# A change to a kernel

A Trainium2 kernel in raw Bass for eight cores. Each change is traced through the code before it is run; then its result is given, and at the end why.

## The inputs

From the reference program:

~~~python
kernel_name = 'mk_xattn_ffn_d2_seqx_r8_2bdd24'
~~~

The reference program's inputs, by name, type and shape, before any split over the cores:

~~~text
x: float32 [4, 256, 256]
ctx_1024: float32 [4, 256, 128]
mask_BxS2_bf1: bool [4, 256]
L0_xattn_Wq: float32 [256, 2048]
L0_xattn_Wk: float32 [128, 1024]
L0_xattn_Wv: float32 [128, 1024]
L0_xattn_Wo: float32 [2048, 256]
L0_ffn_gate_w: float32 [8, 256]
L0_ffn_w_gate: float32 [8, 256, 176]
L0_ffn_w_up: float32 [8, 256, 176]
L0_ffn_w_down: float32 [8, 176, 256]
L0_ffn_shgate_w: float32 [256]
L0_ffn_shw_gate: float32 [256, 352]
L0_ffn_shw_up: float32 [256, 352]
L0_ffn_shw_down: float32 [352, 256]
L1_xattn_in_proj_w: float32 [256, 128]
L1_xattn_conv_w: float32 [256, 1, 4]
L1_xattn_conv_b: float32 [256]
L1_xattn_x_proj_w: float32 [40, 256]
L1_xattn_dt_proj_w: float32 [256, 8]
L1_xattn_dt_proj_b: float32 [256]
L1_xattn_A_log: float32 [256, 16]
L1_xattn_D: float32 [256]
L1_ffn_gate_w: float32 [256, 768]
L1_ffn_up_w: float32 [256, 768]
L1_ffn_down_w: float32 [768, 256]
L1_ffn_gate_scale: float32 [768]
L1_ffn_up_scale: float32 [768]
L1_ffn_down_scale: float32 [256]
~~~

## The kernel

This version passes the check below. Parts that the changes do not touch are left out, as marked.

~~~python
from contextlib import ExitStack
import concourse.bass as bass
from concourse import mybir
F32 = mybir.dt.float32
BF16 = mybir.dt.bfloat16
U8 = mybir.dt.uint8
I32 = mybir.dt.int32
ALU = mybir.AluOpType
ACT = mybir.ActivationFunctionType
AX = mybir.AxisListType
P = 128
CORES = 8
B, T, D = 4, 256, 256
C = 128
HEADS, G = 16, 8
DB = D // P
ST = T // P
TB = T // P
OWN, OTHER = 0, 1
E, HE, HS = 8, 176, 352
CH = 2 * HE
CHUNKS = (E * HE + HS) // CH
CB = -(-CH // P)
CH_LAST = CH - (CB - 1) * P
DOWN_AT = 2 * DB * CH
# ... lines 26 to 29 left out
ROUND = 768
ROUNDS = 3 * PART1 // ROUND
NS, RANK, TAPS = 16, 8, 4
XP = RANK + 2 * NS
ET = 2
PAIRS = NS // 2
BC = 4
BC_TURNS = 2
EPS = 1e-5
MASKED = 1e30
LOG1P = [0.9999999705406568, -0.49999501516786626, 0.3331927134249427, -0.2484436989243044, 0.19111431080478863,
         -0.13674769705383674, 0.07836166801762622, -0.02958850739253811, 0.005253457797007794]
SMALL = [
# ... lines 43 to 46 left out
EARLY = 4
SMALL_AT = {}
SMALL_COLS = 0
# ... lines 50 to 52 left out
ROUNDS_ATT = G + 2
PAIR_IN_ROUND = (None, None, 0, 1, 2, 3, 4, 5, 6, None)
LAST_PAIR_AT_ITEM = 1
FILLS = 8
FILL_BANK = (3, 4, 5, 6, 7, 5, 6, 7)
LATE = 1
SHARED = CHUNKS - 1
CHUNK_ORDER = (SHARED, 0, 1, 2, 3)
ITEMS = [(OTHER, k) for k in CHUNK_ORDER] + [(OWN, k) for k in CHUNK_ORDER]
ITEMS_OF = [[m for m, (tb, _) in enumerate(ITEMS) if tb == block] for block in (OWN, OTHER)]
ROUND_ORDER = (4, 5, 0, 1, 2, 3)
ROUND_STEPS = [(n, step) for n in ROUND_ORDER for step in range(4)]
ROUND_AT_ITEM = (2, 2, 4, 4, 4, 3, 3, 2, 0, 0)
assert sum(ROUND_AT_ITEM) == len(ROUND_STEPS)
ROUNDER = 1.5 * 2.0 ** 20
WARM = (4, 4, 1)
Z_OTHER_AT_ITEM = 8
def build_program(nc, x, ctx_t, ctx_seq, wkv, wq, wo, ffn0, ffn1, small, mask, down_scale, bc_rows, out):
    stack = ExitStack()
    with stack:
        def sb(name, shape, dt=F32):
            return stack.enter_context(nc.sbuf_tensor(name, shape, dt))
        def sem(name):
            return stack.enter_context(nc.semaphore(name))
        sm = sb("sm", [P, SMALL_COLS])
        xs = sb("xs", [P, TB, D])
        ctx = sb("ctx", [P, T])
        seq = sb("seq", [P, T])
# ... lines 81 to 90 left out
        PR = 2
        prob = sb("prob", [P, PR, 2, TB, T])
        ot = sb("ot", [P, G, 2, T])
        s_min = sb("s_min", [P, HEADS * TB])
        s_sum = sb("s_sum", [P, HEADS * TB])
        s_inv = sb("s_inv", [P, HEADS * TB])
        kt = sb("kt", [P, G, T])
        vv = sb("vv", [P, ST, G * P])
        pt = sb("pt", [P, 2, ST, 2, T])
        qt = sb("qt", [P, 2, 2, T])
        xn = sb("xn", [P, TB, D])
        bn = sb("bn", [P, TB, 6])
        mv = sb("mv", [P, TB, 2])
        rstd = sb("rstd", [P, TB])
        neg_half = sb("neg_half", [P, TB])
        half_ident = sb("half_ident", [P, P])
        xc_th = sb("xc_th", [P, 2, ET, T])
        xc, th = xc_th[:, 0, :, :], xc_th[:, 1, :, :]
        uu = sb("uu", [P, ET, T])
        dtt = sb("dtt", [P, ET, T])
        dtu = sb("dtu", [P, ET, T])
        da = sb("da", [P, 2, 2, ET, T])
        ring = sb("ring", [P, 2, 2, ET, T])
        ypair = sb("ypair", [P, 2, ET, P])
        ys = sb("ys", [P, ET, P])
        yz = sb("yz", [P, ET, P])
        xp_rows = sb("xp_rows", [XP, T])
        b_rows = sb("b_rows", [P, BC_TURNS * BC, T])
        c_rows = sb("c_rows", [P, BC_TURNS * BC, P])
        acoef = sb("acoef", [P, ET, NS])
        dhalf = sb("dhalf", [P, ET])
        lg = sb("lg", [P, 10])
        ex = sb("ex", [P, TB, 10])
        gt, eq = sb("gt", [P, E, E]), sb("eq", [P, E, E])
        rk = sb("rk", [P, E])
        r1 = sb("r1", [P, 1])
        cm = sb("cm", [P, TB, 10])
        gcoef, ucoef = sb("gcoef", [P, J1]), sb("ucoef", [P, J1])
        largest = sb("largest", [P, 2, ROUNDS])
        nan_flag = sb("nan_flag", [P, 1])
        HID, HT = 4, 2
        hid = prob[:, :, :, :, :].rearrange("p a h t n -> p (a h t n)")[:, 0:HID * CB * P].rearrange("p (k n) -> p k n", k=HID)
        kt_flat = kt[:, :, :].rearrange("p g t -> p (g t)")
        expo, nan_part = kt_flat[:, 0:ROUND], kt_flat[:, ROUND:2 * ROUND]
        hidt = pt[:, :, :, :, :].rearrange("p a s h t -> p (a s h t)")[:, 0:HT * CB * P].rearrange("p (k b t) -> p k b t", k=HT, b=CB)
        qt_flat = qt[:, :, :, :].rearrange("p a h t -> p (a h t)")
        x_left = qt_flat[:, 0:D].rearrange("p (d t) -> p d t", d=DB)
        x_parts = [qt_flat[:, D + i * P:D + (i + 1) * P].bitcast(BF16).rearrange("p (d t) -> p d t", d=DB) for i in range(3)]
        ring_flat = ring[:, :, :, :, :].rearrange("p a n e l -> p (a n e l)")
        hid1 = ring_flat[:, 0:HID1].rearrange("p (j n) -> p j n", j=J1)
        round16 = [raw1[k].bitcast(BF16) for k in range(2)]
        bank = [stack.enter_context(nc.psum_tensor(f"bank{i}", [P, 512], F32)) for i in range(8)]
        sums = [bank[1], bank[0]]
        misc = bank[1]
        tile1 = lambda n, j, count=1: bank[2 + 2 * (j // 2) + n][:, j % 2 * P:(j % 2 + count) * P]
        kt_fill = lambda i: kt[:, 2 * i:2 * i + 2, :].rearrange("p g t -> p (g t)")
        vv_fill = lambda i: vv[:, (i - 4) // 2, (i - 4) % 2 * 512:((i - 4) % 2 + 1) * 512]
        def small_(name):
            a, b = SMALL_AT[name]
            return sm[:, a:b]
        ident, in_w, xp_w, dt_w = (small_(n) for n in ("ident", "in_w", "xp_w", "dt_w"))
        conv_w, conv_b, dt_b, d_skip = (small_(n) for n in ("conv_w", "conv_b", "dt_b", "d_skip"))
        past_flag, route_w = small_("past_flag"), small_("route_w")
        early_in, small_in, seq_in, ctx_in, x_in, wk_in, wv_in, mask_in, dsc_in, wo_in = (
            sem(n) for n in ("early_in", "small_in", "seq_in", "ctx_in", "x_in", "wk_in", "wv_in", "mask_in", "dsc_in", "wo_in"))
        wq_in = [sem(f"wq_in{i}") for i in range(4)]
        w0_in = [sem(f"w0_in{k}") for k in range(CHUNKS)]
        ffn1_in = [sem(f"ffn1_in{i}") for i in range(3)]
        rows_out, out_done = sem("rows_out"), sem("out_done")
        bc_in = [sem(f"bc_in{i}") for i in range(NS // BC)]
        a_chain, v_chain, g_chain = sem("a_chain"), sem("v_chain"), sem("g_chain")
        mv_ready, rstd_ready, xn_ready, xt_filled, xt_ready = (
            sem(n) for n in ("mv_ready", "rstd_ready", "xn_ready", "xt_filled", "xt_ready"))
        in_filled, conv_done, pre_tanh, pre_u, xp_filled, xp_ready, dt_filled, dt_read, pre_e, dt_ready, a_exp, coef_ready = (
            sem(n) for n in ("in_filled", "conv_done", "pre_tanh", "pre_u", "xp_filled", "xp_ready", "dt_filled",
                             "dt_read", "pre_e", "dt_ready", "a_exp", "coef_ready"))
        da_zero, da_ready, dbu_ready, scanned, times_c, y_init, y_added, y_done, yz_ready, yt_filled = (
            sem(n) for n in ("da_zero", "da_ready", "dbu_ready", "scanned", "times_c", "y_init", "y_added", "y_done", "yz_ready", "yt_filled"))
        fill_done, fill_copied, mbias_ready, many_ready = (sem(n) for n in ("fill_done", "fill_copied", "mbias_ready", "many_ready"))
        q_filled, q_ready = sem("q_filled"), sem("q_ready")
        s_filled, s_masked, p_exp, p_norm, t_filled, pt_ready, v_filled, ot_ready = (
            sem(n) for n in ("s_filled", "s_masked", "p_exp", "p_norm", "t_filled", "pt_ready", "v_filled", "ot_ready"))
        o_summed = [sem("o_summed_own"), sem("o_summed_other")]
        half_ready, xs_kept, y_times_z = sem("half_ready"), sem("xs_kept"), sem("y_times_z")
        lg_filled, lg_copied, eq_ready, lg_ready, lg_exp, shared_exp, pad_zero = (
            sem(n) for n in ("lg_filled", "lg_copied", "eq_ready", "lg_ready", "lg_exp", "shared_exp", "pad_zero"))
        g_filled, u_filled, h_tanh, cm_ready, h_ready, ht_filled, ht_ready, d_done = (
            sem(n) for n in ("g_filled", "u_filled", "h_tanh", "cm_ready", "h_ready", "ht_filled", "ht_ready", "d_done"))
        nan_ready = sem("nan_ready")
        z_tanh, round_step, q1_ready, x_middle, x_low, down_by_row, down_by_column = (
            sem(n) for n in ("z_tanh", "round_step", "q1_ready", "x_middle", "x_low", "down_by_row", "down_by_column"))
        g1_filled, u1_filled, h1_tanh, h1_ready, d1_done, out_ready = (
            sem(n) for n in ("g1_filled", "u1_filled", "h1_tanh", "h1_ready", "d1_done", "out_ready"))
        LN_ATT, LN_MOE_OTHER, LN_MOE_OWN, LN_Z_OTHER, LN_Z_OWN, LN_FP8 = range(6)
        XT_ATT, XT_OTHER, XT_OWN, XT_FP8 = range(4)
        side = lambda tb: 1 if tb == OTHER else 2
        BOTH = (OWN, OTHER)
        block = stack.enter_context(nc.Block())
        @block.sync
        def _(sp):
# ... lines 191 to 193 left out
            sp.dma_start(wq_sb[:, 0, :, 0:4 * P], wq[0][:, :, 0:4 * P]).then_inc(wq_in[0], 16)
            sp.dma_start(mask_sb[:, :], mask.unsqueeze(0).to_broadcast([P, T])).then_inc(mask_in, 16)
            sp.dma_start(wkv_sb[:, G * P:], wkv[:, G * P:]).then_inc(wv_in, 16)
            sp.dma_start(wq_sb[:, 0, :, 4 * P:8 * P], wq[0][:, :, 4 * P:8 * P]).then_inc(wq_in[1], 16)
            def bc_load(k):
                n, turn = slice(k * BC, (k + 1) * BC), slice(k % BC_TURNS * BC, (k % BC_TURNS + 1) * BC)
                if k >= BC_TURNS:
                    sp.wait_ge(times_c, (k - BC_TURNS + 1) * BC // 2)
                sp.dma_start(b_rows[:, turn, :], bc_rows[n, :].unsqueeze(0).to_broadcast([P, BC, T])).then_inc(bc_in[k], 16)
                sp.dma_start(c_rows[:, turn, :], bc_rows[NS + k * BC:NS + (k + 1) * BC, T - P:T].unsqueeze(0)
                             .to_broadcast([P, BC, P])).then_inc(bc_in[k], 16)
            def w0_load(k):
                sp.dma_start(w0[k][:, :], ffn0[k]).then_inc(w0_in[k], 16)
# ... lines 207 to 216 left out
            for k in (2, 0, 1):
                sp.dma_start(raw1[k], ffn1[k]).then_inc(ffn1_in[k], 16)
            sp.dma_start(dscale[:, :], down_scale.unsqueeze(0).to_broadcast([P, D])).then_inc(dsc_in, 16)
            sp.wait_ge(fill_done, FILLS)
            w0_load(CHUNK_ORDER[-1])
# ... lines 222 to 227 left out
        def _(pe):
            mm, transpose = nc.tensor.matmul, nc.tensor.transpose
            def ln_transpose(n, target, blocks):
                pe.wait_ge(xn_ready, n + 1)
                for d in range(DB):
                    for i, tb in enumerate(blocks):
                        at = (d * len(blocks) + i) * P
                        last = transpose(target[:, at:at + P], xn[:, tb, d * P:(d + 1) * P], ident)
                last.then_inc(xt_filled, 1)
            def fill(i):
                b = bank[FILL_BANK[i]]
                if FILL_BANK[i] in FILL_BANK[:i]:
                    pe.wait_ge(fill_copied, max(j for j in range(i) if FILL_BANK[j] == FILL_BANK[i]) + 1)
                if i < 4:
                    for g in (2 * i, 2 * i + 1):
                        last = mm(b[:, g % 2 * T:(g % 2 + 1) * T], wkv_sb[:, g * P:(g + 1) * P], ctx[:, :], start=True, stop=True)
                else:
                    t, half = divmod(i - 4, 2)
                    last = mm(b[:, :], ctx[:, t * P:(t + 1) * P], wkv_sb[:, G * P + half * 512:G * P + (half + 1) * 512],
                              start=True, stop=True)
                last.then_inc(fill_done, 1)
            def keep_clock(n):
                for _ in range(n):
                    mm(bank[2][:, 0:P], half_ident[:, :], half_ident[:, :], start=True, stop=True)
            def dt_rows():
                pe.wait_ge(pre_u, ET)
                pe.wait_ge(small_in, 16)
                for e in range(ET):
                    last = mm(misc[0:XP, 0:T], xp_w[:, e * XP:(e + 1) * XP], uu[:, e, :], start=e == 0, stop=e == ET - 1)
                last.then_inc(xp_filled, 1)
            def dt_steps():
                pe.wait_ge(xp_ready, 1)
                for e in range(ET):
                    last = mm(misc[:, e * T:(e + 1) * T], dt_w[0:RANK, e * P:(e + 1) * P], xp_rows[0:RANK, :], start=True, stop=True)
                last.then_inc(dt_filled, 1)
            def queries(g):
                half, at = divmod(g, G // 2)
                pe.wait_ge(wq_in[g // 2], 16)
                if g == 0:
                    pe.wait_ge(xt_ready, XT_ATT + 1)
                else:
                    pe.wait_ge(q_ready, g)
                for h in range(2):
                    w = slice((2 * at + h) * P, (2 * at + h + 1) * P)
                    for d in range(DB):
                        last = mm(bank[2][:, h * T:(h + 1) * T], wq_sb[:, half, d, w], xnt[:, d, :], start=d == 0, stop=d == DB - 1)
                last.then_inc(q_filled, 1)
            def scores(g):
                pe.wait_ge(q_ready, g + 1)
                for h in range(2):
                    if g == 0:
                        pe.wait_ge(fill_copied, h + 1)
                    else:
                        pe.wait_ge(s_masked, 2 * (g - 1) + h + 1)
                    if g in (1, 2, 3) and h == 0:
                        pe.wait_ge(fill_copied, g // 2 * 2 + 2)
                    for tb in range(TB):
                        last = mm(bank[3 + h][:, tb * T:(tb + 1) * T], qt[:, g % 2, h, tb * P:(tb + 1) * P], kt[:, g, :], start=True, stop=True)
                    last.then_inc(s_filled, 1)
            def prob_transposes(g):
                for h in range(2):
                    if g == 0:
                        pe.wait_ge(fill_copied, 6 + h)
                    else:
                        pe.wait_ge(pt_ready, 2 * (g - 1) + h + 1)
                    pe.wait_ge(p_norm, 2 * g + h + 1)
                    for s in range(ST):
                        for tb in range(TB):
                            at = (s * TB + tb) * P
                            last = transpose(bank[5 + h][:, at:at + P], prob[:, g % PR, h, tb, s * P:(s + 1) * P], ident)
                    last.then_inc(t_filled, 1)
            def values(g):
                pe.wait_ge(pt_ready, 2 * (g + 1))
                if g:
                    pe.wait_ge(ot_ready, g)
                else:
                    pe.wait_ge(fill_copied, FILLS)
                for s in range(ST):
                    last = mm(bank[7][:, :], vv[:, s, g * P:(g + 1) * P], pt[:, g % 2, s, :, :].rearrange("p h t -> p (h t)"),
                              start=s == 0, stop=s == ST - 1)
                last.then_inc(v_filled, 1)
            def outputs(g, tb):
                pe.wait_ge(ot_ready, g + 1)
                if g == 0:
                    pe.wait_ge(wo_in, 16)
                    pe.wait_ge(dt_read, ET)
                for h in range(2):
                    last = mm(sums[tb][:, 0:D], ot[:, g, h, tb * P:(tb + 1) * P], wo_sb[:, 2 * g + h, :],
                              start=g == 0 and h == 0, stop=g == G - 1 and h == 1)
                last.then_inc(o_summed[tb], 1)
# ... lines 318 to 358 left out
            def tokens_of(tb):
                ln_transpose(LN_MOE_OTHER if tb == OTHER else LN_MOE_OWN, bank[6 if tb == OTHER else 7], (tb,))
            def logits_of(tb):
                pe.wait_ge(xt_ready, 1 + side(tb))
                for d in range(DB):
                    last = mm(sums[tb][:, 0:10], xnt[:, d, tb * P:(tb + 1) * P], route_w[:, d * 10:(d + 1) * 10], start=d == 0, stop=d == DB - 1)
                last.then_inc(lg_filled, 1)
            def gate_up(m):
                tb, k = ITEMS[m]
                pe.wait_ge(w0_in[k], 16)
                if m >= 2:
                    pe.wait_ge(h_ready, m - 1)
                for n, filled in enumerate((g_filled, u_filled)):
                    for d in range(DB):
                        at = (n * DB + d) * CH
                        last = mm(bank[2 + 2 * n + m % 2][:, 0:CH], xnt[:, d, tb * P:(tb + 1) * P], w0[k][:, at:at + CH],
                                  start=d == 0, stop=d == DB - 1)
                    last.then_inc(filled, 1)
            def hid_transposes(m):
                pe.wait_ge(h_ready, m + 1)
                if m >= 2:
                    pe.wait_ge(ht_ready, m - 1)
                if m == 0:
                    pe.wait_ge(pad_zero, 1)
                for n in range(CB):
                    last = transpose(bank[6 + m % 2][:, n * P:(n + 1) * P], hid[:, m % HID, n * P:(n + 1) * P], ident)
                last.then_inc(ht_filled, 1)
            def down(m):
                tb, k = ITEMS[m]
                pe.wait_ge(ht_ready, m + 1)
                if m == ITEMS_OF[tb][0]:
                    pe.wait_ge(lg_copied, side(tb))
                for n in range(CB):
                    rows = P if n < CB - 1 else CH_LAST
                    last = mm(sums[tb][:, 0:D], hidt[0:rows, m % HT, n, :], w0[k][0:rows, DOWN_AT + n * D:DOWN_AT + (n + 1) * D],
                              start=m == ITEMS_OF[tb][0] and n == 0, stop=m == ITEMS_OF[tb][-1] and n == CB - 1)
                last.then_inc(d_done, 1)
# ... lines 396 to 399 left out
            M = len(ITEMS)
# ... lines 401 to 428 left out
            pe.wait_ge(round_step, len(ROUND_STEPS))
            def hidden_part(pair, n, i):
                if i:
                    pe.wait_ge((x_middle, x_low)[i - 1], 1)
                for j in (2 * pair, 2 * pair + 1):
                    for d in range(DB):
                        at = 2 * d * ROUND + j * P
                        last = mm(tile1(n, j), round16[n][:, at:at + P], x_parts[i][:, d, :],
                                  start=i == 0 and d == 0 and j % 2 == 0, stop=i == 2 and d == DB - 1 and j % 2 == 1)
                if i == 2:
                    last.then_inc((g1_filled, u1_filled)[n], 1)
            pe.wait_ge(xt_ready, XT_FP8 + 1)
            for pair in range(2):
                for n in range(2):
                    hidden_part(pair, n, 0)
            for pair in range(J1 // 2):
                for n in range(2):
                    for i in range(0 if pair == 2 else 1, 3):
                        hidden_part(pair, n, i)
            pe.wait_ge(down_by_row, 2)
            for j in range(J1):
# ... lines 450 to 453 left out
        def _(act):
            chain = [0]
            def link(ins):
                chain[0] += 1
                ins.then_inc(a_chain, 1)
                act.wait_ge(a_chain, chain[0])
            def copy(dst, src, scale=1.0):
                return nc.scalar.activation(dst, src, ACT.Copy, scale=scale)
# ... lines 462 to 465 left out
            def fill_copy(i):
                act.wait_ge(fill_done, i + 1)
                if i < 4:
                    copy(kt_fill(i), bank[FILL_BANK[i]][:, :]).then_inc(fill_copied, 1)
                else:
                    if i == 4:
                        act.wait_ge(many_ready, 1)
                    copy(vv_fill(i), bank[FILL_BANK[i]][:, :], scale=mask_any[:, 0:1]).then_inc(fill_copied, 1)
            def q_copy(g):
                act.wait_ge(q_filled, g + 1)
                if g >= 2:
                    act.wait_ge(s_filled, 2 * (g - 1))
                copy(qt[:, g % 2, :, :].rearrange("p h t -> p (h t)"), bank[2][:, :]).then_inc(q_ready, 1)
            def softplus_parts():
                act.wait_ge(dt_filled, 1)
                for e in range(ET):
                    last = nc.scalar.activation(th[:, e, :], misc[:, e * T:(e + 1) * T], ACT.Abs, bias=dt_b[:, e:e + 1])
                link(last)
                nc.scalar.activation(dtt[:, :, :], th[:, :, :], ACT.Exp, scale=-1.0).then_inc(pre_e, 1)
                for e in range(ET):
                    nc.scalar.activation(xc[:, e, :], misc[:, e * T:(e + 1) * T], ACT.Relu, bias=dt_b[:, e:e + 1]).then_inc(dt_read, 1)
            def own_inputs():
                act.wait_ge(coef_ready, 1)
                for e in range(ET):
                    nc.scalar.activation(ys[:, e, :], uu[:, e, T - P:T], ACT.Copy, scale=dhalf[:, e:e + 1]).then_inc(y_init, 1)
            def decay(p, i):
                v = 2 * p + i
                if p == 0 and i == 0:
                    act.wait_ge(dt_ready, 1)
                    act.wait_ge(da_zero, 1)
                if p >= 2 and i == 0:
                    act.wait_ge(scanned, p - 1)
                for e in range(ET):
                    nc.scalar.activation(da[:, p % 2, i, e, 1:T], dtt[:, e, 1:T], ACT.Exp, scale=acoef[:, e, v:v + 1]).then_inc(da_ready, 1)
            def prob_exp(g, h):
                act.wait_ge(s_masked, 2 * g + h + 1)
                for tb in range(TB):
                    i = (2 * g + h) * TB + tb
                    p = prob[:, g % PR, h, tb, :]
                    last = nc.scalar.activation(p, p, ACT.Exp, bias=s_min[:, i:i + 1], scale=-1.0, accum_out=s_sum[:, i:i + 1])
                last.then_inc(p_exp, 1)
            def pt_copy(g):
                for h in range(2):
                    act.wait_ge(t_filled, 2 * g + h + 1)
                    if g >= 2 and h == 0:
                        act.wait_ge(v_filled, g - 1)
                    copy(pt[:, g % 2, :, h, :], bank[5 + h][:, :].rearrange("p (s t) -> p s t", s=ST)).then_inc(pt_ready, 1)
            def ot_copy(g):
                act.wait_ge(v_filled, g + 1)
                copy(ot[:, g, :, :].rearrange("p h t -> p (h t)"), bank[7][:, :]).then_inc(ot_ready, 1)
# ... lines 516 to 527 left out
            for r in range(ROUNDS_ATT):
                pair = PAIR_IN_ROUND[r + 1] if r + 1 < ROUNDS_ATT else PAIRS - 1
                if r < G:
                    prob_exp(r, 0)
# ... lines 532 to 541 left out
                if r == 0:
# ... lines 543 to 545 left out
                    own_inputs()
                if pair is not None:
                    decay(pair, 0)
                if r >= 2:
                    ot_copy(r - 2)
                if pair is not None:
                    decay(pair, 1)
                if 1 <= r <= G:
                    pt_copy(r - 1)
            def tokens_copy(tb):
                act.wait_ge(xt_filled, (XT_OTHER if tb == OTHER else XT_OWN) + 1)
                copy(xnt[:, :, tb * P:(tb + 1) * P], bank[6 if tb == OTHER else 7][:, 0:D].rearrange("p (d t) -> p d t", d=DB)).then_inc(xt_ready, 1)
            def logits_exp(tb):
                act.wait_ge(lg_filled, side(tb))
                nc.scalar.activation(ex[:, tb, E:E + 1], sums[tb][:, E:E + 1], ACT.Exp, scale=-1.0).then_inc(shared_exp, 1)
            def gate_exp(tb):
                act.wait_ge(lg_ready, side(tb))
                nc.scalar.activation(ex[:, tb, 0:E], lg[:, 0:E], ACT.Exp).then_inc(lg_exp, 1)
            def hid_tanh(m):
                act.wait_ge(g_filled, m + 1)
                if m == 0:
                    act.wait_ge(pad_zero, 1)
                if m >= HID:
                    act.wait_ge(ht_filled, m - HID + 1)
                nc.scalar.activation(hid[:, m % HID, 0:CH], bank[2 + m % 2][:, 0:CH], ACT.Tanh, scale=0.5).then_inc(h_tanh, 1)
            def hid_copy(m):
                act.wait_ge(ht_filled, m + 1)
                if m >= HT:
                    act.wait_ge(d_done, m - HT + 1)
                copy(hidt[:, m % HT, :, :].rearrange("p b t -> p (b t)"), bank[6 + m % 2][:, 0:CB * P]).then_inc(ht_ready, 1)
            def z_gate(tb, n):
                act.wait_ge(xn_ready, n + 1)
                nc.scalar.activation(yz[:, tb, :], xn[:, tb, 0:P], ACT.Tanh, scale=0.5).then_inc(z_tanh, 1)
            def scale_rows(half):
                act.wait_ge(down_by_column, half + 1)
                for j in range(half * J1 // 2, (half + 1) * J1 // 2):
                    w = raw1[2][:, j * D:(j + 1) * D]
                    last = nc.scalar.activation(w, w, ACT.Identity, scale=ucoef[:, j:j + 1])
                last.then_inc(down_by_row, 1)
# ... lines 585 to 610 left out
        def _(dve):
            v_ = nc.vector
            chain = [0]
            def link(ins):
                chain[0] += 1
                ins.then_inc(v_chain, 1)
                dve.wait_ge(v_chain, chain[0])
            def statistics(n, blocks, source=None):
                for tb in blocks:
                    last = v_.bn_stats(bn[:, tb, :], xs[:, tb, :] if source is None else source)
                link(last)
                for tb in blocks:
                    last = v_.bn_aggr(mv[:, tb, :], bn[:, tb, :])
                link(last)
                at = slice(blocks[0], blocks[-1] + 1)
                v_.tensor_scalar(rstd[:, at].unsqueeze(2), mv[:, at, 1:2], EPS, None, ALU.add).then_inc(mv_ready, 1)
            def normalise(n, blocks, columns=D):
                dve.wait_ge(rstd_ready, n + 1)
                for tb in blocks:
                    last = v_.tensor_scalar(xn[:, tb, 0:columns], xs[:, tb, 0:columns], mv[:, tb, 0:1], rstd[:, tb:tb + 1], ALU.subtract, ALU.mult)
                last.then_inc(xn_ready, 1)
            def conv(e):
                dve.wait_ge(in_filled, 1)
                w = conv_w[:, e * TAPS:(e + 1) * TAPS]
                i = misc[:, e * T:(e + 1) * T]
                link(v_.tensor_scalar(xc[:, e, :], i, w[:, TAPS - 1:TAPS], conv_b[:, e:e + 1], ALU.mult, ALU.add))
                for back in range(1, TAPS):
                    o = xc[:, e, back:T]
                    last = v_.scalar_tensor_tensor(o, i[:, 0:T - back], w[:, TAPS - 1 - back:TAPS - back], o, ALU.mult, ALU.add)
                    if back < TAPS - 1:
                        link(last)
                last.then_inc(conv_done, 1)
            def gated_inputs(e):
                dve.wait_ge(pre_tanh, e + 1)
                v_.scalar_tensor_tensor(uu[:, e, :], th[:, e, :], 1.0, xc[:, e, :], ALU.add, ALU.mult).then_inc(pre_u, 1)
            def coefficients():
                dve.wait_ge(a_exp, 1)
                v_.tensor_scalar(acoef[:, :, :], acoef[:, :, :], -1.0, None, ALU.mult)
                v_.tensor_scalar(gcoef[:, :], small_("g_scale"), -0.5, None, ALU.mult)
                v_.scalar_tensor_tensor(ucoef[:, :], small_("g_scale"), -0.5, small_("u_scale"), ALU.mult, ALU.mult)
                v_.tensor_scalar(half_ident[:, :], ident, 0.5, None, ALU.mult).then_inc(half_ready, 1)
                v_.tensor_scalar(dhalf[:, :], d_skip, 0.5, None, ALU.mult).then_inc(coef_ready, 1)
            def mask_parts():
                dve.wait_ge(mask_in, 16)
                v_.reduce_max(mask_any[:, :], mask_sb[:, :], AX.X).then_inc(many_ready, 1)
                v_.tensor_scalar(mask_bias[:, :], mask_sb[:, :], 1.0, MASKED, ALU.subtract, ALU.mult).then_inc(mbias_ready, 1)
            SOFTPLUS_AT = (0, 3, 6, len(LOG1P))
            def softplus(part):
                if part == 0:
                    dve.wait_ge(pre_e, 1)
                for c in LOG1P[::-1][SOFTPLUS_AT[part]:SOFTPLUS_AT[part + 1]]:
                    if c == LOG1P[-1]:
                        link(v_.tensor_scalar(dtu[:, :, :], dtt[:, :, :], c, None, ALU.mult))
                    else:
                        link(v_.scalar_tensor_tensor(dtu[:, :, :], dtu[:, :, :], c, dtt[:, :, :], ALU.add, ALU.mult))
            def steps_of_time():
                dve.wait_ge(dt_read, ET)
                link(v_.tensor_tensor(dtt[:, :, :], dtu[:, :, :], xc[:, :, :], ALU.add))
                v_.scalar_tensor_tensor(dtu[:, :, 0:T - P], dtt[:, :, 0:T - P], past_flag, uu[:, :, 0:T - P], ALU.mult, ALU.mult)
                v_.tensor_tensor(dtu[:, :, T - P:T], dtt[:, :, T - P:T], uu[:, :, T - P:T], ALU.mult).then_inc(dt_ready, 1)
            def times_b(p):
                if p == 0:
                    dve.wait_ge(dt_ready, 1)
                if 2 * p % BC == 0:
                    dve.wait_ge(bc_in[2 * p // BC], 32)
                if p >= 2:
                    dve.wait_ge(times_c, p - 1)
                if p >= 3:
                    dve.wait_ge(y_added, p - 2)
                at = 2 * p % (BC_TURNS * BC)
                v_.tensor_tensor(ring[:, p % 2, :, :, :], dtu[:, :, :].unsqueeze(1).to_broadcast([P, 2, ET, T]),
                                 b_rows[:, at:at + 2, :].unsqueeze(2).to_broadcast([P, 2, ET, T]), ALU.mult).then_inc(dbu_ready, 1)
            def scan(p):
                chained = ring[:, p % 2, :, :, :].rearrange("p n e l -> p (n e l)")
                dve.wait_ge(da_ready, 2 * ET * (p + 1))
                dve.wait_ge(dbu_ready, p + 1)
                v_.tensor_tensor_scan(chained, da[:, p % 2, :, :, :].rearrange("p n e l -> p (n e l)"), chained, 0.0,
                                      ALU.mult, ALU.add).then_inc(scanned, 1)
            def multiply_c(p):
                dve.wait_ge(scanned, p + 1)
                own = ring[:, p % 2, :, :, T - P:T]
                at = 2 * p % (BC_TURNS * BC)
                v_.tensor_tensor(own if p else ypair[:, :, :, :], own, c_rows[:, at:at + 2, :].unsqueeze(2).to_broadcast([P, 2, ET, P]),
                                 ALU.mult).then_inc(times_c, 1)
            def add_y(p):
                dve.wait_ge(times_c, p + 1)
                if p >= 2:
                    dve.wait_ge(y_added, p - 1)
                v_.tensor_tensor(ypair[:, :, :, :], ypair[:, :, :, :], ring[:, p % 2, :, :, T - P:T], ALU.add).then_inc(y_added, 1)
            def sum_y():
                dve.wait_ge(y_init, ET)
                dve.wait_ge(y_added, PAIRS - 1)
                link(v_.tensor_tensor(ys[:, :, :], ys[:, :, :], ypair[:, 0, :, :], ALU.add))
                v_.tensor_tensor(ys[:, :, :], ys[:, :, :], ypair[:, 1, :, :], ALU.add).then_inc(y_done, 1)
            def mask_scores(g):
                if g == 0:
                    dve.wait_ge(mbias_ready, 1)
                for h in range(2):
                    if g >= PR:
                        dve.wait_ge(t_filled, 2 * (g - PR) + h + 1)
                    dve.wait_ge(s_filled, 2 * g + h + 1)
                    for tb in range(TB):
                        i = (2 * g + h) * TB + tb
                        last = v_.tensor_tensor_reduce(
                            out=prob[:, g % PR, h, tb, :], in0=bank[3 + h][:, tb * T:(tb + 1) * T], in1=mask_bias[:, :],
                            scale=-(float(P) ** -0.5), scalar=3.0e38, op0=ALU.add, op1=ALU.min, accum_out=s_min[:, i:i + 1])
                    last.then_inc(s_masked, 1)
            def normalise_scores(g):
                i = 2 * TB * g
                dve.wait_ge(p_exp, 2 * (g + 1))
                link(v_.reciprocal(s_inv[:, i:i + 2 * TB], s_sum[:, i:i + 2 * TB]))
                for h in range(2):
                    for tb in range(TB):
                        n = i + h * TB + tb
                        p = prob[:, g % PR, h, tb, :]
                        last = v_.tensor_scalar(p, p, s_inv[:, n:n + 1], None, ALU.mult)
                    last.then_inc(p_norm, 1)
            def rounding(i):
                n, step = ROUND_STEPS[i]
                k, at = divmod(n * ROUND, PART1)
                w = raw1[k][:, at:at + ROUND]
                if step == 0:
                    dve.wait_ge(ffn1_in[k], 16)
                if i:
                    dve.wait_ge(round_step, i)
                if step == 0:
                    last = v_.tensor_scalar(expo.bitcast(I32), w.bitcast(I32), 0x7F800000, None, ALU.bitwise_and)
                elif step == 1:
                    last = v_.tensor_scalar(expo, expo, 2.0 ** -6, ROUNDER, ALU.max, ALU.mult)
                elif step == 2:
                    last = v_.tensor_tensor_reduce(out=w, in0=w, in1=expo, scale=1.0, scalar=0.0, op0=ALU.add, op1=ALU.max,
                                                   accum_out=largest[:, 0, n:n + 1])
                else:
                    rounded = round16[k][:, 2 * at:2 * at + ROUND] if k < 2 else w
                    last = v_.tensor_tensor_reduce(out=rounded, in0=expo, in1=w, scale=1.0, scalar=0.0, op0=ALU.subtract, op1=ALU.max,
                                                   accum_out=largest[:, 1, n:n + 1])
                last.then_inc(round_step, 1)
            def overflow_flag():
                dve.wait_ge(round_step, len(ROUND_STEPS))
                both = largest[:, :, 0:2 * PART1 // ROUND]
                link(v_.tensor_scalar(both[:, 0, :], both[:, 0, :], 256.0 * ROUNDER, None, ALU.subtract))
                link(v_.tensor_tensor(both[:, 0, :], both[:, 0, :], both[:, 1, :], ALU.max))
                link(v_.reduce_max(nan_flag[:, :], both[:, 0, :], AX.X))
                v_.tensor_scalar(nan_flag[:, :], nan_flag[:, :], 7.3e35, 0.0, ALU.mult, ALU.mult).then_inc(nan_ready, 1)
            def heads_sum(tb, n):
                dve.wait_ge(o_summed[tb], G)
                link(v_.tensor_tensor(xs[:, tb, :], xs[:, tb, :], sums[tb][:, 0:D], ALU.add))
                statistics(n, (tb,))
            dve.wait_ge(x_in, 16)
            statistics(LN_ATT, BOTH)
            mask_parts()
            normalise(LN_ATT, BOTH)
            dve.wait_ge(early_in, 16)
            conv(0)
            conv(1)
            gated_inputs(0)
            gated_inputs(1)
            for r in range(ROUNDS_ATT):
                pair = PAIR_IN_ROUND[r]
                if r < G:
                    mask_scores(r)
                if r == 0:
                    coefficients()
                    normalise_scores(0)
                    softplus(0)
                if r == 1:
                    softplus(1)
                    normalise_scores(1)
                    softplus(2)
                    steps_of_time()
                    times_b(0)
                if pair is not None:
                    scan(pair)
                if 2 <= r < G:
                    normalise_scores(r)
                if pair is not None:
                    if pair + 1 < PAIRS:
                        times_b(pair + 1)
                    multiply_c(pair)
                    if pair:
                        add_y(pair)
            heads_sum(OTHER, LN_MOE_OTHER)
            normalise(LN_MOE_OTHER, (OTHER,))
            heads_sum(OWN, LN_MOE_OWN)
            normalise(LN_MOE_OWN, (OWN,))
            def shared_gate(tb):
                dve.wait_ge(shared_exp, side(tb))
                e = ex[:, tb, E:E + 1]
                link(v_.tensor_scalar(e, e, 1.0, None, ALU.add))
                link(v_.reciprocal(e, e))
                v_.tensor_scalar(cm[:, tb, E:E + 1], e, 0.5, None, ALU.mult).then_inc(cm_ready, 1)
            def gates(tb):
                dve.wait_ge(lg_filled, side(tb))
                last = v_.tensor_copy(lg[:, :], sums[tb][:, 0:10])
                last.then_inc(lg_copied, 1)
                dve.wait_ge(lg_copied, side(tb))
                logits = lg[:, 0:E]
                a = logits.unsqueeze(1).to_broadcast([P, E, E])
                c = logits.unsqueeze(2).to_broadcast([P, E, E])
                v_.tensor_tensor(gt[:, :, :], a, c, ALU.is_gt)
                v_.tensor_tensor(eq[:, :, :], a, c, ALU.is_equal)
                link(v_.reduce_max(r1[:, :], logits, AX.X))
                eq_flat = eq[:, :, :].rearrange("p e j -> p (e j)")
                v_.tensor_tensor(eq_flat, eq_flat, small_("lower"), ALU.mult).then_inc(eq_ready, 1)
                v_.tensor_scalar(logits, logits, r1[:, 0:1], None, ALU.subtract).then_inc(lg_ready, 1)
                dve.wait_ge(eq_ready, side(tb))
                link(v_.tensor_tensor(gt[:, :, :], gt[:, :, :], eq[:, :, :], ALU.add))
                link(v_.reduce_sum(rk[:, :], gt[:, :, :], AX.X))
                link(v_.tensor_scalar(rk[:, :], rk[:, :], 1.5, None, ALU.is_lt))
                dve.wait_ge(lg_exp, side(tb))
                weights = ex[:, tb, 0:E]
                link(v_.tensor_tensor(weights, weights, rk[:, :], ALU.mult))
                link(v_.reduce_sum(r1[:, :], weights, AX.X))
                link(v_.reciprocal(r1[:, :], r1[:, :]))
                v_.tensor_scalar(cm[:, tb, 0:E], weights, r1[:, 0:1], 0.5, ALU.mult, ALU.mult).then_inc(cm_ready, 1)
            def hidden(m):
                tb, k = ITEMS[m]
                dve.wait_ge(h_tanh, m + 1)
                h = hid[:, m % HID, 0:CH]
                link(v_.scalar_tensor_tensor(h, h, 1.0, bank[2 + m % 2][:, 0:CH], ALU.add, ALU.mult))
                dve.wait_ge(u_filled, m + 1)
                dve.wait_ge(cm_ready, 2 * side(tb) - (k == SHARED))
                for e, lo, hi in [(2 * k, 0, HE), (2 * k + 1, HE, CH)] if k != SHARED else [(E, 0, CH)]:
                    last = v_.scalar_tensor_tensor(hid[:, m % HID, lo:hi], bank[4 + m % 2][:, lo:hi], cm[:, tb, e:e + 1],
                                                   hid[:, m % HID, lo:hi], ALU.mult, ALU.mult)
                last.then_inc(h_ready, 1)
            def keep_residual(n, source):
                statistics(n, (OWN,), source)
                v_.tensor_copy(xs[:, OWN, :], source).then_inc(xs_kept, 1)
                dve.wait_ge(xs_kept, 1 if n == LN_Z_OWN else 2)
            def residual(tb, n):
                dve.wait_ge(d_done, ITEMS_OF[tb][-1] + 1)
                if tb == OTHER:
                    link(v_.tensor_tensor(xs[:, tb, :], xs[:, tb, :], sums[tb][:, 0:D], ALU.add))
                    statistics(n, (tb,))
                else:
                    keep_residual(n, sums[OWN][:, 0:D])
            def multiply_y(tb):
                dve.wait_ge(y_done, 1)
                dve.wait_ge(xn_ready, (LN_Z_OTHER if tb == OTHER else LN_Z_OWN) + 1)
                v_.tensor_tensor(ys[:, tb, :], ys[:, tb, :], xn[:, tb, 0:P], ALU.mult).then_inc(y_times_z, 1)
            def gate_y(tb):
                g = yz[:, tb, :]
                dve.wait_ge(y_times_z, side(tb))
                dve.wait_ge(z_tanh, side(tb))
                v_.scalar_tensor_tensor(g, g, 1.0, ys[:, tb, :], ALU.add, ALU.mult).then_inc(yz_ready, 1)
            shared_gate(OTHER)
            gates(OTHER)
            for m in range(len(ITEMS)):
                hidden(m)
                if m == 2:
                    shared_gate(OWN)
                    gates(OWN)
                if m == LAST_PAIR_AT_ITEM:
                    scan(PAIRS - 1)
                    multiply_c(PAIRS - 1)
                    add_y(PAIRS - 1)
                    sum_y()
                for i in range(ROUND_AT_ITEM[m]):
                    rounding(sum(ROUND_AT_ITEM[:m]) + i)
                if m == Z_OTHER_AT_ITEM - 1:
                    overflow_flag()
                    residual(OTHER, LN_Z_OTHER)
                if m == Z_OTHER_AT_ITEM:
                    normalise(LN_Z_OTHER, (OTHER,), P)
                    multiply_y(OTHER)
                    gate_y(OTHER)
            residual(OWN, LN_Z_OWN)
            normalise(LN_Z_OWN, (OWN,), P)
            multiply_y(OWN)
            gate_y(OWN)
            dve.wait_ge(yt_filled, 1)
            keep_residual(LN_FP8, bank[0][:, 0:D])
            normalise(LN_FP8, (OWN,))
            dve.wait_ge(xt_ready, XT_FP8 + 1)
            link(v_.tensor_tensor(x_left, misc[:, 0:D].rearrange("p (d t) -> p d t", d=DB), x_parts[0], ALU.subtract))
            v_.tensor_copy(x_parts[1], x_left).then_inc(x_middle, 1)
            dve.wait_ge(x_middle, 1)
            v_.tensor_tensor(x_parts[2], x_left, x_parts[1], ALU.subtract).then_inc(x_low, 1)
            for j in range(0, J1, 2):
                dve.wait_ge(h1_tanh, j + 2)
                both = hid1[:, j:j + 2, :].rearrange("p j t -> p (j t)")
                link(v_.scalar_tensor_tensor(both, both, 1.0, tile1(0, j, 2), ALU.add, ALU.mult))
                dve.wait_ge(u1_filled, j // 2 + 1)
                v_.tensor_tensor(both, both, tile1(1, j, 2), ALU.mult).then_inc(h1_ready, 1)
# ... lines 896 to 898 left out
        def _(pool):
            gp = nc.gpsimd
            chain = [0]
            def link(ins):
                chain[0] += 1
                ins.then_inc(g_chain, 1)
                pool.wait_ge(g_chain, chain[0])
            link(gp.memset(neg_half[:, :], -0.5))
            gp.memset(da[:, :, :, :, 0:1], 0.0).then_inc(da_zero, 1)
            def inverse_root(n, first, last):
                pool.wait_ge(mv_ready, n + 1)
                r = rstd[:, first:last + 1]
                gp.tensor_tensor(r, r, neg_half[:, first:last + 1], ALU.pow).then_inc(rstd_ready, 1)
            def overflow(n):
                k, at = divmod(n * ROUND, PART1)
                w = raw1[k][:, at:at + ROUND]
                pool.wait_ge(round_step, ROUND_STEPS.index((n, 3)) + 1)
                if n != ROUND_ORDER[0]:
                    pool.wait_ge(q1_ready, ROUND_ORDER.index(n))
                link(gp.tensor_scalar(nan_part, w, 7.3e35, 0.0, ALU.mult, ALU.mult))
                gp.tensor_tensor(w, nan_part, w, ALU.add).then_inc(q1_ready, 1)
            def scale_down(half):
                if half == 0:
                    pool.wait_ge(dsc_in, 16)
                    pool.wait_ge(q1_ready, 2)
                w = raw1[2][:, half * PART1 // 2:(half + 1) * PART1 // 2].rearrange("p (j d) -> p j d", d=D)
                gp.tensor_tensor(w, w, dscale[:, :].unsqueeze(1).to_broadcast([P, J1 // 2, D]), ALU.mult).then_inc(down_by_column, 1)
            inverse_root(LN_ATT, OWN, OTHER)
            pool.wait_ge(t_filled, HEADS)
            gp.memset(hid[:, :, CH:CB * P], 0.0).then_inc(pad_zero, 1)
            inverse_root(LN_MOE_OTHER, OTHER, OTHER)
            inverse_root(LN_MOE_OWN, OWN, OWN)
            overflow(ROUND_ORDER[0])
            overflow(ROUND_ORDER[1])
            scale_down(0)
            scale_down(1)
            inverse_root(LN_Z_OTHER, OTHER, OTHER)
            inverse_root(LN_Z_OWN, OWN, OWN)
            inverse_root(LN_FP8, OWN, OWN)
def kernel(x, ctx_1024, mask_BxS2_bf1, L0_xattn_Wq, L0_xattn_Wk, L0_xattn_Wv, L0_xattn_Wo, L0_ffn_gate_w, L0_ffn_w_gate,
           L0_ffn_w_up, L0_ffn_w_down, L0_ffn_shgate_w, L0_ffn_shw_gate, L0_ffn_shw_up, L0_ffn_shw_down,
           L1_xattn_in_proj_w, L1_xattn_conv_w, L1_xattn_conv_b, L1_xattn_x_proj_w, L1_xattn_dt_proj_w,
           L1_xattn_dt_proj_b, L1_xattn_A_log, L1_xattn_D, L1_ffn_gate_w, L1_ffn_up_w, L1_ffn_down_w,
           L1_ffn_gate_scale, L1_ffn_up_scale, L1_ffn_down_scale):
    import concourse.bacc as bacc
    import numpy as np
    from concourse.bass_utils import run_bass_kernel_spmd
    f32 = np.float32
    def blocks(w):
        n = w.shape[0] // P
        return w.reshape(n, P, -1).transpose(1, 0, 2).reshape(P, -1)
    def swapped(w, half, axis):
        return np.roll(np.asarray(w), -P * half, axis=axis)
    wkv = np.concatenate([np.asarray(L0_xattn_Wk), np.asarray(L0_xattn_Wv)], axis=1)
    gate = np.concatenate([np.asarray(L0_ffn_w_gate).transpose(1, 0, 2).reshape(D, E * HE), np.asarray(L0_ffn_shw_gate)], axis=1)
    up = np.concatenate([np.asarray(L0_ffn_w_up).transpose(1, 0, 2).reshape(D, E * HE), np.asarray(L0_ffn_shw_up)], axis=1)
    down = np.concatenate([np.asarray(L0_ffn_w_down).reshape(E * HE, D), np.asarray(L0_ffn_shw_down)])
    down = np.concatenate([down.reshape(CHUNKS, CH, D), np.zeros((CHUNKS, CB * P - CH, D), f32)], axis=1)
    cut = lambda w: w.reshape(DB, P, CHUNKS, CH).transpose(2, 1, 0, 3).reshape(CHUNKS, P, DB * CH)
# ... lines 958 to 960 left out
    route[:, E] = np.asarray(L0_ffn_shgate_w)
    lower = np.broadcast_to((np.arange(E)[None, :] < np.arange(E)[:, None]).astype(f32).reshape(1, E * E), (P, E * E))
    xp_scale = np.full((P, 1), 0.5, f32)
    xp_scale[RANK:RANK + NS] = 0.25
    def weights(half):
        own = lambda w, axis=0: swapped(w, half, axis)
        dt_w[:RANK] = own(L1_xattn_dt_proj_w).T
        parts = {
            "ident": np.eye(P, dtype=f32), "in_w": own(L1_xattn_in_proj_w).T, "xp_w": blocks(own(np.asarray(L1_xattn_x_proj_w).T)), "dt_w": dt_w,
            "a_log": blocks(own(L1_xattn_A_log)), "conv_w": blocks(own(np.asarray(L1_xattn_conv_w).reshape(ET * P, TAPS))),
            "conv_b": blocks(own(L1_xattn_conv_b)[:, None]), "dt_b": blocks(own(L1_xattn_dt_proj_b)[:, None]),
            "d_skip": blocks(own(L1_xattn_D)[:, None]), "g_scale": blocks(np.asarray(L1_ffn_gate_scale)[:, None]),
            "u_scale": blocks(np.asarray(L1_ffn_up_scale)[:, None]), "route_w": blocks(own(route)), "lower": lower, "xp_scale": xp_scale,
            "past_flag": np.full((P, 1), half, f32),
        }
# ... lines 976 to 988 left out
    for core in range(CORES):
        b, half = divmod(core, 2)
        past = ctx[b, 0:P] if half else np.zeros((P, C), f32)
        tokens = swapped(swapped(xa[b], half, 0), half, 1).reshape(TB, P, D).transpose(1, 0, 2)
        mine = by_half[half]
        arrays = {
# ... lines 995 to 999 left out
    args = [nc.dram_tensor(name, a.shape, mybir.dt.from_np(a.dtype), kind="ExternalInput").ap() for name, a in given[0].items()]
    out = nc.dram_tensor("out", (P, D), F32, kind="ExternalOutput").ap()
    bc_rows = nc.dram_tensor("bc_rows", (2 * NS, T), F32, kind="Internal").ap()
# ... lines 1003 to 1006 left out
~~~

## The check

Each version is built for the chip and then run in the instruction-level simulator with its race detector on. The run must end, and the outputs must be finite and agree with the reference within bounds. A version can fail by a data race, a semaphore race, a deadlock, NaN or inf, wrong values, a read of memory that it has not written, or a refusal by the build. The simulator fills memory that was never written with NaN and refuses most reads of bytes that still belong to an earlier tile.

## Change 1, to the kernel above

~~~diff
--- before.py
+++ after.py
@@ -159,6 +159,7 @@
         rows_out, out_done = sem("rows_out"), sem("out_done")
         bc_in = [sem(f"bc_in{i}") for i in range(NS // BC)]
         a_chain, v_chain, g_chain = sem("a_chain"), sem("v_chain"), sem("g_chain")
+        inv_ready = sem("inv_ready")
         mv_ready, rstd_ready, xn_ready, xt_filled, xt_ready = (
             sem(n) for n in ("mv_ready", "rstd_ready", "xn_ready", "xt_filled", "xt_ready"))
         in_filled, conv_done, pre_tanh, pre_u, xp_filled, xp_ready, dt_filled, dt_read, pre_e, dt_ready, a_exp, coef_ready = (
@@ -668,18 +669,6 @@
                 link(v_.tensor_tensor(dtt[:, :, :], dtu[:, :, :], xc[:, :, :], ALU.add))
                 v_.scalar_tensor_tensor(dtu[:, :, 0:T - P], dtt[:, :, 0:T - P], past_flag, uu[:, :, 0:T - P], ALU.mult, ALU.mult)
                 v_.tensor_tensor(dtu[:, :, T - P:T], dtt[:, :, T - P:T], uu[:, :, T - P:T], ALU.mult).then_inc(dt_ready, 1)
-            def times_b(p):
-                if p == 0:
-                    dve.wait_ge(dt_ready, 1)
-                if 2 * p % BC == 0:
-                    dve.wait_ge(bc_in[2 * p // BC], 32)
-                if p >= 2:
-                    dve.wait_ge(times_c, p - 1)
-                if p >= 3:
-                    dve.wait_ge(y_added, p - 2)
-                at = 2 * p % (BC_TURNS * BC)
-                v_.tensor_tensor(ring[:, p % 2, :, :, :], dtu[:, :, :].unsqueeze(1).to_broadcast([P, 2, ET, T]),
-                                 b_rows[:, at:at + 2, :].unsqueeze(2).to_broadcast([P, 2, ET, T]), ALU.mult).then_inc(dbu_ready, 1)
             def scan(p):
                 chained = ring[:, p % 2, :, :, :].rearrange("p n e l -> p (n e l)")
                 dve.wait_ge(da_ready, 2 * ET * (p + 1))
@@ -692,11 +681,6 @@
                 at = 2 * p % (BC_TURNS * BC)
                 v_.tensor_tensor(own if p else ypair[:, :, :, :], own, c_rows[:, at:at + 2, :].unsqueeze(2).to_broadcast([P, 2, ET, P]),
                                  ALU.mult).then_inc(times_c, 1)
-            def add_y(p):
-                dve.wait_ge(times_c, p + 1)
-                if p >= 2:
-                    dve.wait_ge(y_added, p - 1)
-                v_.tensor_tensor(ypair[:, :, :, :], ypair[:, :, :, :], ring[:, p % 2, :, :, T - P:T], ALU.add).then_inc(y_added, 1)
             def sum_y():
                 dve.wait_ge(y_init, ET)
                 dve.wait_ge(y_added, PAIRS - 1)
@@ -715,16 +699,10 @@
                             out=prob[:, g % PR, h, tb, :], in0=bank[3 + h][:, tb * T:(tb + 1) * T], in1=mask_bias[:, :],
                             scale=-(float(P) ** -0.5), scalar=3.0e38, op0=ALU.add, op1=ALU.min, accum_out=s_min[:, i:i + 1])
                     last.then_inc(s_masked, 1)
-            def normalise_scores(g):
+            def invert_sums(g):
                 i = 2 * TB * g
                 dve.wait_ge(p_exp, 2 * (g + 1))
-                link(v_.reciprocal(s_inv[:, i:i + 2 * TB], s_sum[:, i:i + 2 * TB]))
-                for h in range(2):
-                    for tb in range(TB):
-                        n = i + h * TB + tb
-                        p = prob[:, g % PR, h, tb, :]
-                        last = v_.tensor_scalar(p, p, s_inv[:, n:n + 1], None, ALU.mult)
-                    last.then_inc(p_norm, 1)
+                v_.reciprocal(s_inv[:, i:i + 2 * TB], s_sum[:, i:i + 2 * TB]).then_inc(inv_ready, 1)
             def rounding(i):
                 n, step = ROUND_STEPS[i]
                 k, at = divmod(n * ROUND, PART1)
@@ -771,24 +749,19 @@
                     mask_scores(r)
                 if r == 0:
                     coefficients()
-                    normalise_scores(0)
+                    invert_sums(0)
                     softplus(0)
                 if r == 1:
                     softplus(1)
-                    normalise_scores(1)
+                    invert_sums(1)
                     softplus(2)
                     steps_of_time()
-                    times_b(0)
                 if pair is not None:
                     scan(pair)
                 if 2 <= r < G:
-                    normalise_scores(r)
+                    invert_sums(r)
                 if pair is not None:
-                    if pair + 1 < PAIRS:
-                        times_b(pair + 1)
                     multiply_c(pair)
-                    if pair:
-                        add_y(pair)
             heads_sum(OTHER, LN_MOE_OTHER)
             normalise(LN_MOE_OTHER, (OTHER,))
             heads_sum(OWN, LN_MOE_OWN)
@@ -864,7 +837,7 @@
                 if m == LAST_PAIR_AT_ITEM:
                     scan(PAIRS - 1)
                     multiply_c(PAIRS - 1)
-                    add_y(PAIRS - 1)
+                if m == LAST_PAIR_AT_ITEM + 1:
                     sum_y()
                 for i in range(ROUND_AT_ITEM[m]):
                     rounding(sum(ROUND_AT_ITEM[:m]) + i)
@@ -923,11 +896,43 @@
                     pool.wait_ge(q1_ready, 2)
                 w = raw1[2][:, half * PART1 // 2:(half + 1) * PART1 // 2].rearrange("p (j d) -> p j d", d=D)
                 gp.tensor_tensor(w, w, dscale[:, :].unsqueeze(1).to_broadcast([P, J1 // 2, D]), ALU.mult).then_inc(down_by_column, 1)
+            def times_b(p):
+                if p == 0:
+                    pool.wait_ge(dt_ready, 1)
+                if 2 * p % BC == 0:
+                    pool.wait_ge(bc_in[2 * p // BC], 32)
+                if p >= 2:
+                    pool.wait_ge(times_c, p - 1)
+                if p >= 3:
+                    pool.wait_ge(y_added, p - 2)
+                at = 2 * p % (BC_TURNS * BC)
+                gp.tensor_tensor(ring[:, p % 2, :, :, :], dtu[:, :, :].unsqueeze(1).to_broadcast([P, 2, ET, T]),
+                                 b_rows[:, at:at + 2, :].unsqueeze(2).to_broadcast([P, 2, ET, T]), ALU.mult).then_inc(dbu_ready, 1)
+            def add_y(p):
+                pool.wait_ge(times_c, p + 1)
+                if p >= 2:
+                    pool.wait_ge(y_added, p - 1)
+                gp.tensor_tensor(ypair[:, :, :, :], ypair[:, :, :, :], ring[:, p % 2, :, :, T - P:T], ALU.add).then_inc(y_added, 1)
+            def normalise_scores(g):
+                i = 2 * TB * g
+                pool.wait_ge(inv_ready, g + 1)
+                p = prob[:, g % PR, :, :, :].rearrange("p h t n -> p (h t) n")
+                gp.tensor_tensor(p, p, s_inv[:, i:i + 2 * TB].unsqueeze(2).to_broadcast([P, 2 * TB, T]), ALU.mult).then_inc(p_norm, 2)
             inverse_root(LN_ATT, OWN, OTHER)
+            for r in range(G + 1):
+                if r < G:
+                    normalise_scores(r)
+                if r >= 2:
+                    add_pair = PAIR_IN_ROUND[r]
+                    if add_pair:
+                        add_y(add_pair)
+                if 1 <= r:
+                    times_b(r - 1)
             pool.wait_ge(t_filled, HEADS)
             gp.memset(hid[:, :, CH:CB * P], 0.0).then_inc(pad_zero, 1)
             inverse_root(LN_MOE_OTHER, OTHER, OTHER)
             inverse_root(LN_MOE_OWN, OWN, OWN)
+            add_y(PAIRS - 1)
             overflow(ROUND_ORDER[0])
             overflow(ROUND_ORDER[1])
             scale_down(0)
~~~

### Trace

1. The hunks in order:
 - `inv_ready` is a new semaphore.
 - `times_b` leaves the Vector queue. It writes `ring` and reads `dtu` and `b_rows`.
 - `add_y` leaves Vector. It updates `ypair` from `ring`.
 - `normalise_scores` becomes `invert_sums` on Vector: it waits `p_exp`, writes `s_inv` and increments `inv_ready`.
 - The Vector round loop loses `times_b` and `add_y`.
 - In the item loop `add_y(7)` is dropped and `sum_y` moves to m = 2.
 - Pool gains all three functions, a loop over r = 0..8, and `add_y(PAIRS - 1)` after the MOE inverse roots. `p_norm` now rises by 2 per instruction.

2. Names and semaphore count. `inv_ready` is made once, incremented in `invert_sums` and waited for in Pool's `normalise_scores`. The printed `sem(...)` calls total roughly 110, below the 256 on the core, of which some are reserved.

3. `normalise_scores(g)` shapes. `prob[:, g % PR, :, :, :]` is [P,2,2,256], viewed as [P,4,256] in order (h t). `s_inv[:, 4g:4g+4]` holds columns `(2g+h)*TB+tb` = 4g + 2h + tb, the same order. For g = 7 the columns are 28..31 of 32. Both inputs are fp32 in SBUF, the broadcast has step 0 inside, and no PSUM operand reaches Pool. The form matches `scale_down`, which already multiplies by a broadcast on Pool.

4. Is the exponential ordered before Pool's in-place multiply? ACT increments `p_exp` after each head. Vector does `dve.wait_ge(p_exp, 2 * (g + 1))`, then the reciprocal increments `inv_ready`. Pool waits `inv_ready >= g+1`. At g = 0: p_exp 2, inv_ready 1. At g = 7: 16 and 8. The chain covers both `prob` and `s_inv`. Removing the `link` around the reciprocal leaves no Vector reader of `s_inv`.

5. The `p_norm` step of 2. PE waits `2*g + h + 1`: 1 and 2 for g = 0, 15 and 16 for g = 7. After g Pool instructions the value is 2g, so neither head starts before the single instruction that covers both. Only Pool increments it, and the increment is attached to the multiply. Is 2 allowed? The Trainium skill's overview says compute semaphores increment by 1, while the increments here were all 1 or 16 before. It says nothing of a refusal for 2, so a build risk stays open, judged small.

6. Reuse of `prob`. `mask_scores(2)` overwrites slot 0 after `t_filled >= h+1`. `t_filled` comes from transposes that waited on `p_norm`, hence after Pool's write. For g = 7 the wait is `2*5+h+1`. Pool's later `memset(hid...)`, which aliases `prob`, waits `t_filled >= 16`, so all eight multiplies and all reads are finished.

7. `times_b(0)` on Pool reads `dtu` after `dt_ready >= 1`. That increment sits only on the second write (`T-P:T`). The first write is an earlier Vector instruction. The PSUM page of the Trainium skill calls the Vector queue strict FIFO, and the increment fires on completion of the later instruction. That covers the first half. `dtu` is never written again.

8. `b_rows` and `c_rows`. Pool waits `bc_in[k] >= 32` at p = 0, 2, 4, 6. Vector's `multiply_c` reads `c_rows` and no longer waits for `bc_in`. It follows `scan(p)`, which waits `dbu_ready >= p+1`, and Pool increments that only after the `bc_in` wait. Closed transitively. Reload k = 2 waits `times_c >= 2`; pairs 0 and 1 are multiplied, so their scans ran and Pool's `times_b(0)` and `times_b(1)` had finished. k = 3 waits for 4 and covers rows of pairs 2 and 3.

9. `ring` slots. `times_b(2)` writes slot 0: `times_c >= 1` puts it behind `multiply_c(0)`, which moved pair 0 to `ypair`. `times_b(3)` writes slot 1 after `times_c >= 2` and `y_added >= 1`, i.e. `add_y(1)` complete. `times_b(7)`: `times_c >= 6`, `y_added >= 5`, so `add_y(5)` has read slot 1. The explicit `y_added` waits matter, and they are present.

10. `ypair`. `add_y(1)` waits `times_c >= 2`, behind `multiply_c(0)`'s write. `add_y(p)` waits `y_added >= p-1` from p = 2 on. Calls are 1..6 in the loop plus 7 later: seven increments. `sum_y` waits `y_added >= 7`, so it sees the full sum and orders Vector behind Pool's last read of `ring`. The later overlay `hid1` depends on `y_done` through `multiply_y` and the layer-1 path, so the overlay is behind that read too.

11. Deadlock, first trips. Pool r = 0: norm(0), needs Vector's round 0. r = 1: norm(1), then `times_b(0)`, needs `steps_of_time` in Vector round 1; Vector's round 1 waits nothing new from Pool. Vector round 2: `mask_scores(2)` needs norm(0), `scan(0)` needs `times_b(0)`: both ahead in Pool's order. Pool r = 2: norm(2) needs `invert_sums(2)`, which follows `scan(0)`. Then `times_b(1)`.

12. Middle and last trips. Pool r = 4: norm(4) needs Vector round 4 after `scan(2)`, whose `times_b(2)` was at Pool r = 3. `add_y(2)` needs `multiply_c(2)`, the same Vector round. Pool r = 7 gives norm(7), `add_y(5)`, `times_b(6)`; Vector round 8 then runs `scan(6)`. Pool r = 8: `PAIR_IN_ROUND[8]` is 6, so `add_y(6)`, then `times_b(7)`. `PAIR_IN_ROUND[2]` is 0 and falsy, rightly skipping pair 0. No cycle appears.

13. The tail. `pad_zero` follows `t_filled >= 16`, not the last pair. Pool's `add_y(7)` waits `times_c >= 8`, from Vector item 1; items 0 and 1 need `pad_zero` and the MOE inverse roots, both issued earlier on Pool. Vector then does item 2, the OWN gates and `sum_y`. The first `overflow` needs `round_step` 4, reached in item 1 after `multiply_c(7)`. `inverse_root(LN_Z_OTHER)` keeps its place. `y_done` is needed only at item 8.

14. Removed Vector waits: `dt_ready`, `bc_in`, `times_c`, `y_added` and the reciprocal link. Vector's later `scan` on the same slot is behind `dbu_ready`, which carries them. Parts of the PE, ACT and SP order are left out; the diff does not alter them.

15. Engine rules. `times_b` operands have three free dimensions, as on Vector. All start at partition 0 in fp32. Sharing of the SBUF port with Vector costs time only.

16. Weighing: no fault found. The riskiest new access is Pool writing `ring[:, p % 2]` against Vector's scan and multiply and its own adds, closed by `pool.wait_ge(times_c, p - 1)` and `pool.wait_ge(y_added, p - 2)`. The remaining doubt is the increment by 2. The forecast is a pass.

Verdict before the run: it passes the check (chance of passing: 88 in 100).

### Result

The version passed the check. It also gave the right result on a Trainium2 chip.

## Why change 1 passed

A near version deadlocked:

~~~text
DeadlockException: Deadlock detected!
simulate(): machine quiescent with 55 timeline(s) still parked — deadlock:
  core 0 I-1181: parked on SemWait { wait: SyncWait { sync_type: semaphore, id: 133, ant_name: Some("rstd_ready"), wait_mode: sem_ge_imm, wait_value: Some(2), wait_reg: None }, receive_overhead_ns: 7 }
  core 0 I-1521: parked on SemWait { wait: SyncWait { sync_type: semaphore, id: 153, ant_name: Some("times_c"), wait_mode: sem_ge_imm, wait_value: Some(8), wait_reg: None }, receive_overhead_ns: 8 }
[cut]
~~~

From that version to this one:

~~~diff
--- before.py
+++ after.py
@@ -929,9 +929,9 @@
                 if 1 <= r:
                     times_b(r - 1)
-            add_y(PAIRS - 1)
             pool.wait_ge(t_filled, HEADS)
             gp.memset(hid[:, :, CH:CB * P], 0.0).then_inc(pad_zero, 1)
             inverse_root(LN_MOE_OTHER, OTHER, OTHER)
             inverse_root(LN_MOE_OWN, OWN, OWN)
+            add_y(PAIRS - 1)
             overflow(ROUND_ORDER[0])
             overflow(ROUND_ORDER[1])
~~~

The pass holds because Pool runs its queue in program order and its last add sits behind the work that feeds it. `add_y(PAIRS - 1)` waits `times_c >= 8`. The eighth `times_c` comes from Vector's `multiply_c(PAIRS - 1)`, called at item `LAST_PAIR_AT_ITEM` = 1. Vector reaches that item only after `normalise(LN_MOE_OTHER, (OTHER,))` and `normalise(LN_MOE_OWN, (OWN,))`, which wait `rstd_ready >= 2` and `>= 3`. Pool supplies those counts in `inverse_root(LN_MOE_OTHER, ...)` and `inverse_root(LN_MOE_OWN, ...)`. It also supplies `pad_zero`, which `hid_tanh(0)` needs before `hidden(0)`.

Here all three stand before `add_y(PAIRS - 1)`. In the near version the add stood before them. The message shows both sides: I-1181 parked on `rstd_ready` 2 fits the first `normalise`, and I-1521 parked on `times_c` 8 fits the add on Pool. Each held back the increment the other needed.

The new data sharing closes too. Slots of `ring` are reused only after `pool.wait_ge(times_c, p - 1)` and `pool.wait_ge(y_added, p - 2)`. The multiply of `prob` follows `inv_ready`, itself behind `p_exp`. The deciding rule, a cycle between two in-order queues, comes from the code and is confirmed by the message.

The trace in hindsight. The forecast was right. Step 13 decided it: it placed `times_c >= 8` at Vector item 1 and saw that items 0 and 1 need `pad_zero` and the MOE inverse roots, "both issued earlier on Pool".

Step 13 is false in "`y_done` is needed only at item 8": item 8 is the first need, and `multiply_y(OWN)` after the item loop waits for it as well. The verdict is unaffected.

Step 14 claims too much for `dbu_ready`. It carries the waits of `times_b`, but not the waits of `add_y(PAIRS - 1)`. Pool's reads of `s_inv` are covered by `inv_ready`, and the `add_y` waits moved to Pool with the function, with `sum_y` waiting `y_added >= 7`. The verdict is again unaffected.

The claim in step 10 that the `hid1` overlay is behind Pool's last read rests on left-out ACT lines. The result settles the doubt of step 5: `.then_inc(p_norm, 2)` was built, and gave right results in the simulator and on the chip.

To carry over. When work moves to another in-order queue, check for each moved wait that everything its producer needs from that same queue is issued before it, above all for the last, peeled call outside the loop.
